# A change to a kernel

A Trainium2 kernel in raw Bass. Each change is traced through the code before it is run; then its result is given, and at the end why.

## The inputs

From the reference program:

~~~python
kernel_name = 'mk_decoder_preln_d1_seqx_r8_4a897d'
~~~

The reference program's inputs, by name, type and shape:

~~~text
x: float32 [32, 64, 512]
ctx_4096: float32 [32, 64, 512]
mask_1x1xSxS2_ff0: float32 [1, 1, 64, 64]
L0_attn_wq: float32 [512, 512]
L0_attn_wk: float32 [512, 128]
L0_attn_wv: float32 [512, 128]
L0_attn_wo: float32 [512, 512]
L0_xattn_Wq: float32 [4096, 512]
L0_xattn_Wk: float32 [1024, 512]
L0_xattn_Wv: float32 [1024, 512]
L0_xattn_Wo: float32 [512, 4096]
L0_xattn_q_norm_w: float32 [128]
L0_xattn_k_norm_w: float32 [128]
L0_ffn_gate_w: float32 [512, 8]
L0_ffn_up_w: float32 [512, 1024]
L0_ffn_down_w: float32 [1024, 512]
L0_ffn_fc1_w: float32 [512, 256]
L0_ffn_fc2_w: float32 [256, 512]
L0_ffn_expert_w: float32 [256, 256]
L0_ffn_ln_gamma: float32 [512]
L0_ffn_ln_beta: float32 [512]
~~~

## The kernel

This version passes the check below. Parts that the changes do not touch are left out, as marked.

~~~python
from contextlib import ExitStack
import numpy as np
import concourse.bass as bass
from concourse import mybir
F32 = mybir.dt.float32
FR = mybir.dt.float32r
BF16 = mybir.dt.bfloat16
ALU = mybir.AluOpType
ACT = mybir.ActivationFunctionType
AX_X = mybir.AxisListType.X
P = 128
D = 512
KC = D // P
SEQ = 64
# ... lines 15 to 17 left out
NT = HALF // P
NSEQ = HALF // SEQ
NG = 8
REP = 4
# ... lines 22 to 29 left out
CHUNKS = NT // 2
USES = 3
TURN = USES * CHUNKS
ACC1 = 4 * NT + 6
ACC3 = NT + 7 * CHUNKS
LEAD = 4
PRING = 4
URING = 6
SRING = 3
W_KV, W_Q, W_O, W_OT = 0, 1024, 3072, 5120
W_H = 4096
PIECES = [(W_KV, 512), (W_KV + 512, 512), (W_Q, 1024), (W_Q + 1024, 1024), (W_O, 1024), (W_O + 1024, 1024)]
N_PIECES = 6 + 6 * NG + 8
N_CONST = 14
# ... lines 44 to 50 stand in the diff
         "*q0 *ctx0 *ctx1 *q1 *ctx2 *ctx3 *q2 *ctx4 *ctx5 *q3 *ctx6 *ctx7 " + SELF_END)
BETWEEN = (FFN + " *ln0 *ln1 latt3 up30 up31 up32 up33 *ln2 *ln3 *ln4 *ln5 *kv0 *kv1 *kv2 *q0 *q1 *ln6 *ln7 *kv3 "
           "*ctx0 *ctx1 *q2 *ctx2 *ctx3 *ctx4 *q3 *ctx5 *ctx6 *ctx7 " + SELF_END)
LAST = FFN + " latt3 up30 up31 up32 up33"
def numbered(names, first):
    return {name.strip("*"): first + n for n, name in enumerate(names.split())
            if name[0] == "*" or name in SELF_END.split()}
# ... lines 58 to 60 left out
A3 = [ffn_numbered(BETWEEN), ffn_numbered(LAST)]
class Count:
    def __init__(self, sem, n0, n1, n2, n3, by=1):
        self.sem, self.n0, self.n1, self.n2, self.n3, self.by = sem, n0, n1, n2, n3, by
class Place:
    def __init__(self, stage, half, turn=None):
        self.stage, self.half, self.turn = stage, half, turn
    def at(self, c, k):
        value = c.n0 + k
        if self.stage > 1:
            value += c.n1
        if self.stage > 2:
            value += NG * c.n2
        value = self.half * (c.by * (c.n1 + NG * c.n2 + c.n3)) + c.by * value
        if self.stage == 2 and c.n2:
            value = self.turn * (c.by * c.n2) + value
        return value
# ... lines 78 to 85 left out
def decoder_block(nc, x_in, ctx_in, mask_in, w_self, w_cross, qn_in, kn_in, w_ffn,
                  f1g_in, expt_in, fc2_in, gamma_in, beta_in, out):
    with ExitStack() as stack:
# ... lines 89 to 93 left out
        def count(name, n0, n1, n2, n3, by=1):
            c = Count(stack.enter_context(nc.semaphore(name)), n0, n1, n2, n3, by)
            if n0:
                credited.append(c)
            return c
# ... lines 99 to 120 left out
        qsq = kspace[:].rearrange("p (t h d) -> p t h d", t=2, h=REP)
# ... lines 122 to 132 left out
        qkss, qkve, qkrs = (sb(n, [P, 2, 2 * REP + 2]) for n in ("qkss", "qkve", "qkrs"))
# ... lines 134 to 136 left out
        q1t = qb[:].rearrange("p (b l r q) -> p b l r q", l=2, r=REP, q=SEQ // 2)
        q2t = qb[:, 0:1024].rearrange("p (t j h q) -> p t j h q", t=2, j=4, h=REP)
# ... lines 139 to 141 left out
        qraw = qb[:, 2048:4096].rearrange("p (t h d) -> p t h d", t=4, h=REP)
# ... lines 143 to 151 left out
        both_hi = w_hi[:, W_OT:W_OT + 1024].rearrange("p (n b q) -> p b n q", b=2, q=SEQ)
        both_lo = w_lo[:, W_OT:W_OT + 1024].rearrange("p (n b q) -> p b n q", b=2, q=SEQ)
# ... lines 154 to 156 left out
        quad = stack.enter_context(nc.psum_tensor("quad", [P, 4, COLS], F32))
# ... lines 158 to 161 left out
        both_ot = ot.rearrange("p b (n q) -> p b n q", q=SEQ)
        const_step = count("const_step", 0, 0, 0, 0)
        causal_made = count("causal_made", 0, 0, 0, 0)
        gsel4_made = count("gsel4_made", 0, 0, 0, 0)
        gaps_clear = count("gaps_clear", 0, 1, 0, 0)
        const_ld, const_made, wqk_made, w23_rdy, w23_hi_done, w23_lo_done, f1g_hi_done, f1g_lo_done = (
            count(n, 0, 0, 0, 0) for n in ("const_ld", "const_made", "wqk_made", "w23_rdy", "w23_hi_done",
                                           "w23_lo_done", "f1g_hi_done", "f1g_lo_done"))
        x_ld = [count(f"x_ld{i}", 0, 1, 0, 0, by=16) for i in range(4)]
        gamma_ld = count("gamma_ld", 0, 0, 0, 1, by=16)
        x_st = [count(f"x_st{i}", 1, 0, 0, 1, by=16) for i in range(NT)]
        ctx_ld = [count(f"ctx_ld{i}", 0, NT // 2, 0, 0, by=16) for i in range(2)]
# ... lines 174 to 176 left out
        zone_clear = count("zone_clear", 0, 0, 0, 0)
        acc_rdy = count("acc_rdy", 1, ACC1, TURN, ACC3)
        acc_free = [count(f"acc_free{i}", 1, ACC1 // 2, TURN // 2, ACC3 // 2) for i in range(2)]
        ctx_hi_done = count("ctx_hi_done", 0, NT, 0, 0)
        ln_bn, ln_aggr, ln_veps, ln_rstd, ln_xn, ln_hi_done = (
            count(n, 0, 2 * NT, 0, NT) for n in ("ln_bn", "ln_aggr", "ln_veps", "ln_rstd", "ln_xn", "ln_hi_done"))
        q_sum = count("q_sum", 2, 0, NT, 0)
        k_sum = count("k_sum", 2, 0, CHUNKS, 0)
        qk_ve, qk_rs, qk_nrm = (count(n, 0, 0, CHUNKS, 0) for n in ("qk_ve", "qk_rs", "qk_nrm"))
        kt_done, sib_done, qt_done = (count(n, 0, 0, CHUNKS, 0) for n in ("kt_done", "sib_done", "qt_done"))
        kbd_done = count("kbd_done", 0, NSEQ, 0, 0)
        vbd_done = count("vbd_done", 0, NSEQ, 0, 0)
        pv_done = count("pv_done", 0, UNITS1, 0, 0)
        ot_rdy = count("ot_rdy", 0, 0, CHUNKS, 0)
        sc_rdy, s_add, s_max, s_sub, s_exp, s_sum, s_rec, s_nrm, pt_rdy, pt_done = (
            count(n, 1, UNITS1, CHUNKS, 0) for n in ("sc_rdy", "s_add", "s_max", "s_sub", "s_exp", "s_sum",
# ... lines 193 to 198 stand in the diff
            count(n, 0, 0, 0, 4 * CHUNKS) for n in ("hsq_done", "ht_hi_done", "ht_lo_done"))
        latt_hi_done = count("latt_hi_done", 0, 0, 0, CHUNKS)
        top_done, route_done, y_bn, y_aggr, y_ve, y_rs, xb_done, x_out = (
            count(n, 0, 0, 0, NT) for n in ("top_done", "route_done", "y_bn", "y_aggr", "y_ve", "y_rs",
                                            "xb_done", "x_out"))
        block = stack.enter_context(nc.Block())
        def use(place, k, j):
# ... lines 206 to 212 left out
        def piece_target(stage_no, n, part):
# ... lines 214 to 218 left out
            up = min(n, 3)
            return (w_hi, w_lo)[part][:, up * 1024:(up + 1) * 1024], 1024
        def evacuated(eng, at, n):
            eng.wait_ge(acc_free[n % 2].sem, at(acc_free[n % 2], n // 2 + 1))
# ... lines 223 to 228 left out
        def by_sequence(columns):
            return columns.rearrange("p (b h q) -> p b h q", b=2, h=REP)
        def by_head(columns):
            return columns.rearrange("p (h b q) -> p b h q", b=2, h=REP)
# ... lines 233 to 241 left out
        def _(sp):
            for c in credited:
                sp.sem_inc(c.sem, c.n0 * c.by)
            def load_constants():
# ... lines 246 to 248 left out
                for h in range(REP):
# ... lines 250 to 325 left out
        def _(pe):
# ... lines 327 to 344 left out
            def project_kv(at, n, m, a_hi, a_lo):
                to = acc_bank(at, n)
                for t in range(2):
                    i = 2 * m + t
                    for k in range(KC):
                        w = slice(W_KV + k * 256, W_KV + (k + 1) * 256)
# ... lines 351 to 354 left out
            def transpose_probs(at, u, buffer):
# ... lines 356 to 359 left out
                pe.wait_ge(pt_done.sem, at(pt_done, u))
# ... lines 361 to 363 left out
            def project_part(at, i, made, h, to, free):
                if h == 0:
                    pe.wait_ge(ot_hi_done.sem, at(ot_hi_done, made))
                    pe.wait_ge(ot_lo_done.sem, at(ot_lo_done, made))
                    pe.wait_ge(y_free.sem, at(y_free, free))
                hi, lo = (blocks(o[:, i % 2, :]) for o in (ot_hi, ot_lo))
                w = slice(W_O + h * D, W_O + (h + 1) * D)
                ins = split_mm(to[:], hi[:, h], lo[:, h], w_hi[:, w], w_lo[:, w], h == 0, h == REP - 1)
                if h == REP - 1:
                    ins.then_inc(y_rdy.sem, 1)
            def project_out(at, i, made):
                for h in range(REP):
                    project_part(at, i, made, h, y[i % 2], i - 1)
# ... lines 377 to 383 left out
            def project_chunk_kv(place, k):
                if k % CHUNKS == 0:
                    pieces_split(place, 6 * (k // CHUNKS) + 1)
                project_kv(*use(place, k, C_KV), k % CHUNKS, cx_hi, cx_lo)
            def project_chunk_q(place, k):
                if k % CHUNKS == 0:
                    pieces_split(place, 6 * (k // CHUNKS) + 3)
# ... lines 391 to 429 left out
            def first_projections():
                for m in range(CHUNKS):
# ... lines 432 to 434 left out
                for n in range(REP):
# ... lines 436 to 458 left out
            def self_attention(half):
                place = Place(1, half)
                at = place.at
                evacuated(pe, at, A1[half]["kv2"])
                evacuated(pe, at, A1[half]["kv3"])
# ... lines 464 to 472 left out
                def scores1(u):
                    b, l = u // 2, u % 2
                    if u in (0, UNITS1 // 2):
                        for n in range(REP):
                            evacuated(pe, at, A1[half][f"q{n + (REP if u else 0)}"])
                    pe.wait_ge(kbd_done.sem, at(kbd_done, b + 1))
                    pe.wait_ge(s_add.sem, at(s_add, u))
                    keys = slice(0, SEQ) if l else slice(0, SEQ // 2)
                    masks = slice(0, SEQ) if l else slice(SEQ // 2, SEQ)
# ... lines 482 to 484 left out
                    for t in range(2):
                        rows = slice(t * SEQ, (t + 1) * SEQ)
# ... lines 487 to 489 left out
                def values1(u):
                    b, l = u // 2, u % 2
                    i = b // 2
                    pe.wait_ge(pt_done.sem, at(pt_done, u + 1))
                    pe.wait_ge(vbd_done.sem, at(vbd_done, b + 1))
                    if u % 4 == 0:
                        pe.wait_ge(ot_lo_done.sem, at(ot_lo_done, i - 1))
                    for k in range(4):
                        to = ot[32 * k:32 * (k + 1), i % 2].rearrange("p (b r l q) -> p b l r q", b=2, r=REP, l=2)
# ... lines 499 to 530 left out
                for h in range(1, REP):
# ... lines 532 to 539 left out
                project_out(at, NT - 1, NT)
                scores2(first, 0)
# ... lines 542 to 544 left out
                scores2(first, 1)
                transpose_probs2(first.at, 0, -2)
                project_chunk_kv(first, 3)
                values2(first, 0, 2)
                project_chunk_q(first, 3)
            def scores2(place, k, after=None):
                at = place.at
                pe.wait_ge(qt_done.sem, at(qt_done, k + 1))
                pe.wait_ge(sib_done.sem, at(sib_done, k + 1))
                pe.wait_ge(s_add.sem, at(s_add, k))
                pe.wait_ge(ot_lo_done.sem, at(ot_lo_done, max(k - 1, 0) if after is None else after))
                for t in range(2):
                    for j in range(4):
                        for i in range(4):
                            rows = slice(32 * i, 32 * (i + 1))
                            first = 32 * (1 - i % 2)
                            for h in range(2):
                                ins = nc.tensor.matmul(
                                    quad[h * SEQ:(h + 1) * SEQ, i, t * SEQ:(t + 1) * SEQ],
                                    q2t[rows, t, j, 2 * h:2 * h + 2, :].rearrange("p h q -> p (h q)"),
                                    k2t[rows, t, j, first:first + SEQ], start=j == 0, stop=j == 3)
                ins.then_inc(sc_rdy.sem, 1)
            def transpose_probs2(at, k, tile):
                pe.wait_ge(s_nrm.sem, at(s_nrm, k + 1))
                pe.wait_ge(y_free.sem, at(y_free, tile + 1))
                for n in range(4):
                    ins = nc.tensor.transpose(y[0][:, n * P:(n + 1) * P], prob[:, k % PRING, n * P:(n + 1) * P],
                                              ident[:])
                ins.then_inc(pt_rdy.sem, 1)
            def values2(place, k, scored):
                at = place.at
                pe.wait_ge(pt_done.sem, at(pt_done, k + 1))
                pe.wait_ge(s_add.sem, at(s_add, scored))
                pe.wait_ge(ot_lo_done.sem, at(ot_lo_done, k))
                for t in range(2):
                    for b in range(2):
                        rows = slice(b * SEQ, (b + 1) * SEQ)
                        probs = probt[rows, k % 2, t * 256:(t + 1) * 256].rearrange("p (l h q) -> p h l q", l=2, h=REP)
                        ins = nc.tensor.matmul(ot[:, b, t * 256:(t + 1) * 256],
                                               kv[rows, 2 * (k % CHUNKS) + t, P:2 * P], probs, start=True, stop=True)
                ins.then_inc(ot_rdy.sem, 1)
            def outputs(place, k, t):
                if t == 0 and k % CHUNKS == 0:
                    pieces_split(place, 5)
                project_out(place.at, 2 * k + t, k + 1)
            def slot(place, k):
                outputs(place, k, 0)
                outputs(place, k, 1)
                scores2(place, k + 2)
                transpose_probs2(place.at, k + 1, 2 * k)
                project_chunk_kv(place, k + 4)
                values2(place, k + 1, k + 3)
                project_chunk_q(place, k + 4)
            def cross_attention(half):
                with nc.Fori(0, NG - 1, engines=bass.OrderedEngineSet([pe.engine]), head_slot={pe.engine: 0}) as turn:
                    for c in range(CHUNKS):
                        slot(Place(2, half, turn), c)
            def last_turn_and_ffn(half):
# ... lines 603 to 605 left out
                def up(q, m):
                    if q == 0 and m in (0, 1, 2):
                        pieces_split(place, m)
                    elif q == 0:
                        pieces_split(place, 7)
                    tokens = slice(q * 256, (q + 1) * 256)
                    to = acc_bank(at, A3[half][f"up{q}{m}"])
                    for f in range(2):
                        for k in range(KC):
                            w = slice(m * 1024 + k * 256 + f * P, m * 1024 + k * 256 + (f + 1) * P)
                            ins = split_mm(to[:, f * 256:(f + 1) * 256], w_hi[:, w], w_lo[:, w],
                                           xn_hi[:, k, tokens], xn_lo[:, k, tokens], k == 0, k == KC - 1)
                    ins.then_inc(acc_rdy.sem, 1)
                def latent(q):
# ... lines 620 to 627 stand in the diff
                        ins.then_inc(acc_rdy.sem, 1)
                def transpose_latent(q):
                    for t in range(2):
                        evacuated(pe, at, A3[half][f"lat{q}{t}"])
                    to = acc_bank(at, A3[half][f"latt{q}"])
                    for l in range(2):
                        for t in range(2):
# ... lines 635 to 637 left out
                def down(q, t):
# ... lines 639 to 642 left out
                    for f in range(INNER // P):
# ... lines 644 to 646 left out
                        w = slice(f * D, (f + 1) * D)
                        split_mm(y[t][:], ht_hi[:, f, t * P:(t + 1) * P], ht_lo[:, f, t * P:(t + 1) * P],
                                 dn_hi[:, w], dn_lo[:, w], f == 0, False)
                    evacuated(pe, at, A3[half][f"latt{q}"])
                    for l in range(2):
                        ins = split_mm(y[t][:], latt_hi[:, l, t * P:(t + 1) * P], latt_lo[:, l, t * P:(t + 1) * P],
                                       w23_hi[:, l, :], w23_lo[:, l, :], False, l == 1)
# ... lines 654 to 659 stand in the diff
                outputs(turn, 0, 0)
                values2(turn, 1, 3)
                outputs(turn, 0, 1)
# ... lines 663 to 689 stand in the diff
                down(0, 1)
                norm(7)
                transpose_latent(1)
                for q in range(1, CHUNKS):
                    for m in range(4):
                        up(q, m)
                    if q + 1 < CHUNKS:
                        latent(q + 1)
# ... lines 698 to 702 left out
                    if q + 1 < CHUNKS:
# ... lines 704 to 714 left out
        def _(act):
            def split_piece(place, n):
                act.wait_ge(w_ld[place.slot(n)], place.landed(n))
                target, width = piece_target(place.stage, n, 0)
                nc.scalar.copy(target, stage[:, place.slot(n), 0:width]).then_inc(w_hi_done, 1)
            def transposed_hi(at, n, target, done):
                act.wait_ge(acc_rdy.sem, at(acc_rdy, n + 1))
                nc.scalar.copy(target, blocks(acc[n % 2])).then_inc(done.sem, 1)
            def exps(at, u, buffer):
                act.wait_ge(s_sub.sem, at(s_sub, u + 1))
                nc.scalar.activation(prob[:, buffer, :], prob[:, buffer, :], ACT.Exp).then_inc(s_exp.sem, 1)
# ... lines 726 to 729 left out
            def evacuate_probs(at, u, buffer):
                act.wait_ge(pt_rdy.sem, at(pt_rdy, u + 1))
                nc.scalar.copy(probt[:, buffer, :], pt[:]).then_inc(pt_done.sem, 1)
            def output_hi(i):
                nc.scalar.copy(by_head(ot_hi[:, i % 2, :]), by_sequence(ot[:, i % 2, :])).then_inc(ot_hi_done.sem, 1)
            def keys_and_values(place, k):
# ... lines 736 to 739 left out
                c = k % CHUNKS
                nc.scalar.copy(kv[:, 2 * c:2 * c + 2, :], whole)
                nc.scalar.activation(ksq[:, k % 2], whole[:, :, 0:P], ACT.Square).then_inc(acc_free[n % 2].sem, 1)
            def queries(place, k, t):
# ... lines 744 to 748 left out
                nc.scalar.copy(qraw[:, 2 * (k % 2) + t], blocks(acc[n % 2]))
                nc.scalar.activation(qsq[:, t], blocks(acc[n % 2]), ACT.Square).then_inc(acc_free[n % 2].sem, 1)
            def first_norm_hi(half, i):
                transposed_hi(Place(1, half).at, A1[half][f"ln{i}"], tile_of(xn_hi, i), ln_hi_done)
            def ctx_hi(half, i):
                transposed_hi(Place(1, half).at, A1[half][f"ctx{i}"], tile_of(cx_hi, i), ctx_hi_done)
            def self_kv(half, m):
                at, n = Place(1, half).at, A1[half][f"kv{m}"]
                act.wait_ge(acc_rdy.sem, at(acc_rdy, n + 1))
                nc.scalar.copy(kv[:, 2 * m:2 * m + 2, :], acc[n % 2][:].rearrange("p (t c) -> p t c", t=2)
                               ).then_inc(acc_free[n % 2].sem, 1)
            def self_queries(half, q):
                at, n = Place(1, half).at, A1[half][f"q{q}"]
                s, r = q // REP, q % REP
# ... lines 763 to 766 left out
            def first_projections():
# ... lines 768 to 770 left out
                for m in range(CHUNKS):
# ... lines 772 to 776 left out
                for n in range(REP):
# ... lines 778 to 782 left out
                    if n == 2:
                        act.wait_ge(const_ld.sem, 16 * N_CONST)
                        nc.scalar.copy(f1g_hi[:], f1g_raw).then_inc(f1g_hi_done.sem, 1)
            def second_projections():
                place = Place(1, 1)
                for n, m in ((0, 0), (1, 0), (2, 1)):
                    act.wait_ge(acc_rdy.sem, Place(3, 0).at(acc_rdy, A3[0][f"up3{m}"] + 1))
# ... lines 790 to 792 left out
                act.wait_ge(acc_rdy.sem, Place(3, 0).at(acc_rdy, A3[0]["up32"] + 1))
# ... lines 794 to 806 left out
                act.wait_ge(y_rdy.sem, place.at(y_rdy, 0))
# ... lines 808 to 817 left out
            def self_attention(half):
                place = Place(1, half)
                at = place.at
                for m in range(2):
                    n = A1[half][f"kt{m}"]
                    act.wait_ge(acc_rdy.sem, at(acc_rdy, n + 1))
                    nc.scalar.copy(kt[:, m * COLS:(m + 1) * COLS], acc[n % 2][:]).then_inc(acc_free[n % 2].sem, 1)
                def spread_values(b):
                    if b == 0:
                        act.wait_ge(zone_clear.sem, 1)
                        evacuated(act, at, A1[half]["kv2"])
                        evacuated(act, at, A1[half]["kv3"])
                    if b >= 4:
                        act.wait_ge(pv_done.sem, at(pv_done, 2 * b - 6))
                    rows = slice((b % 2) * SEQ, (b % 2 + 1) * SEQ)
                    values = kv[rows, b // 2, P:2 * P].rearrange("p (i g d) -> p g i d", i=4, g=2)
                    for g2 in range(2):
                        ins = nc.scalar.copy(own_block(b % 4, g2), values[:, g2])
                    ins.then_inc(vbd_done.sem, 1)
                def copy_scores(u):
                    act.wait_ge(sc_rdy.sem, at(sc_rdy, u + 1))
                    target = seen(u, u % URING).rearrange("p (t g) k -> p t g k", t=2)
                    nc.scalar.copy(target, pair[:, :, :, 0:target.shape[-1]]).then_inc(s_add.sem, 1)
                spread_values(0)
                spread_values(1)
                if half == 0:
                    for l in range(2):
                        act.wait_ge(w23_rdy.sem, l + 1)
                        nc.scalar.copy(w23_hi[:, l, :], y[l][:]).then_inc(w23_hi_done.sem, 1)
# ... lines 847 to 885 left out
                sibling_keys(first.at, 0)
                queries(first, 1, 1)
                exps(first.at, 0, 0)
                keys_and_values(first, 2)
                sibling_keys(first.at, 1)
# ... lines 891 to 893 left out
            def sibling_keys(at, k):
                act.wait_ge(kt_done.sem, at(kt_done, k + 1))
                for i in range(4):
                    o = i ^ 1
                    first = 64 * (1 - i % 2)
                    ins = nc.scalar.copy(k2t[32 * i:32 * (i + 1), :, :, first:first + 32],
                                         k2t[32 * o:32 * (o + 1), :, :, 32:64])
                ins.then_inc(sib_done.sem, 1)
            def evacuate_probs2(at, k):
                act.wait_ge(pt_rdy.sem, at(pt_rdy, k + 1))
                nc.scalar.copy(probt[:, k % 2, :], y[0][:]).then_inc(pt_done.sem, 1)
            def outputs_hi(at, k):
                act.wait_ge(ot_rdy.sem, at(ot_rdy, k + 1))
                act.wait_ge(y_rdy.sem, at(y_rdy, 2 * k))
                nc.scalar.copy(both_hi, both_ot).then_inc(ot_hi_done.sem, 1)
            def out_weights(place, n):
                act.wait_ge(y_rdy.sem, place.at(y_rdy, 0))
                split_piece(place, n)
            def slot(place, k, next_group=True):
# ... lines 913 to 915 left out
                evacuate_probs2(at, k)
                if k == 0:
                    out_weights(place, 5)
                exps(at, k + 1, (k + 1) % PRING)
                keys_and_values(place, k + 3)
                outputs_hi(at, k)
# ... lines 922 to 925 left out
                sibling_keys(at, k + 2)
# ... lines 927 to 930 left out
            def cross_attention(half):
                with act.Fori(0, NG - 1) as turn:
                    for c in range(CHUNKS):
                        slot(Place(2, half, turn), c)
            def last_turn_and_ffn(half):
# ... lines 936 to 938 left out
                def norm_hi(i):
                    transposed_hi(at, A3[half][f"ln{i}"], tile_of(xn_hi, i), ln_hi_done)
                def rectify(q, m):
                    n = A3[half][f"up{q}{m}"]
                    act.wait_ge(acc_rdy.sem, at(acc_rdy, n + 1))
                    if q > 0:
                        act.wait_ge(ht_lo_done.sem, at(ht_lo_done, 4 * q + m - 3))
                    nc.scalar.activation(hsq[:, m, :], acc[n % 2][:], ACT.Relu).then_inc(acc_free[n % 2].sem, 1)
                def hidden_hi(q, m):
                    act.wait_ge(hsq_done.sem, at(hsq_done, 4 * q + m + 1))
                    nc.scalar.copy(ht_hi[:, 2 * m:2 * m + 2, :].rearrange("p f t -> p (f t)"), hsq[:, m, :]
                                   ).then_inc(ht_hi_done.sem, 1)
                def latent_hi(q):
                    n = A3[half][f"latt{q}"]
# ... lines 953 to 990 stand in the diff
                latent_hi(1)
                for q in range(1, CHUNKS):
                    rectify(q, 0)
                    rectify(q, 1)
                    hidden_hi(q, 0)
                    rectify(q, 2)
                    hidden_hi(q, 1)
                    rectify(q, 3)
# ... lines 999 to 1003 left out
                    if q + 1 < CHUNKS:
# ... lines 1005 to 1014 left out
        def _(dve):
            def rest(target, whole, high):
                return nc.vector.tensor_tensor(target, whole, high.bitcast(F32), ALU.subtract)
            def transposed_lo(at, n, hi, lo, done, k):
                dve.wait_ge(done.sem, at(done, k))
                rest(lo, blocks(acc[n % 2]), hi).then_inc(acc_free[n % 2].sem, 1)
# ... lines 1021 to 1049 left out
            def transposed(place, k):
                at = place.at
                dve.wait_ge(qk_nrm.sem, at(qk_nrm, k + 1))
                dve.wait_ge(sc_rdy.sem, at(sc_rdy, k))
                c = k % CHUNKS
                nc.vector.transpose(k2t[:, :, :, 32:64],
                                    kv[:, 2 * c:2 * c + 2, 0:P].rearrange("p t (j d) -> p t j d", j=4)
                                    ).then_inc(kt_done.sem, 1)
                for t in range(2):
                    ins = nc.vector.transpose(q2t[:, t],
                                              qraw[:, 2 * (k % 2) + t].rearrange("p h (j d) -> p j h d", j=4))
                ins.then_inc(qt_done.sem, 1)
# ... lines 1062 to 1065 left out
            def sums(at, u, buffer):
                dve.wait_ge(s_exp.sem, at(s_exp, u + 1))
                nc.vector.tensor_reduce(psum_[:, buffer, :], prob[:, buffer, :].rearrange("p (g k) -> p g k", g=8),
                                        AX_X, ALU.add).then_inc(s_sum.sem, 1)
                dve.wait_ge(s_sum.sem, at(s_sum, u + 1))
                nc.vector.reciprocal(prec[:, buffer, :], psum_[:, buffer, :]).then_inc(s_rec.sem, 1)
            def output_lo(at, i):
                dve.wait_ge(ot_hi_done.sem, at(ot_hi_done, i + 1))
                rest(by_head(ot_lo[:, i % 2, :]), by_sequence(ot[:, i % 2, :]), by_head(ot_hi[:, i % 2, :])
                     ).then_inc(ot_lo_done.sem, 1)
            def update_x(at, i):
                dve.wait_ge(y_rdy.sem, at(y_rdy, i + 1))
# ... lines 1078 to 1088 left out
            def experts_lo():
                for l in range(2):
                    dve.wait_ge(w23_hi_done.sem, l + 1)
                    rest(w23_lo[:, l, :], y[l][:], w23_hi[:, l, :]).then_inc(w23_lo_done.sem, 1)
# ... lines 1093 to 1096 left out
            def first_norm(half, i):
                normalise(Place(1, half).at, 0, i, A1[half][f"ln{i - 2}"] if i >= 2 else None)
            def first_norm_lo(half, i):
                layernorm_lo(Place(1, half).at, 0, A1[half][f"ln{i}"], i)
# ... lines 1101 to 1103 left out
            def first_projections():
                first_statistics(0, 0)
                first_statistics(0, 1)
                for m in range(CHUNKS):
                    first_norm(0, 2 * m)
                    first_norm(0, 2 * m + 1)
                    if m + 1 < CHUNKS:
# ... lines 1111 to 1113 left out
                    if m + 1 < CHUNKS:
# ... lines 1115 to 1130 left out
            def key_squares(place, k):
                before, n = use(place, k, C_KV)
                evacuated(dve, before, n)
                nc.vector.tensor_reduce(qkss[:, k % 2, 2 * REP:], ksq[:, k % 2], AX_X, ALU.add).then_inc(k_sum.sem, 1)
            def query_squares(place, k, t):
                before, n = use(place, k, C_Q + t)
                evacuated(dve, before, n)
                nc.vector.tensor_reduce(qkss[:, k % 2, t * REP:(t + 1) * REP], qsq[:, t], AX_X, ALU.add
# ... lines 1139 to 1144 left out
            def scale_chunk(at, k):
                dve.wait_ge(qk_rs.sem, at(qk_rs, k + 1))
                c = k % CHUNKS
                for t in range(2):
                    keys = kv[:, 2 * c + t, 0:P]
                    nc.vector.scalar_tensor_tensor(keys, keys, qkrs[:, k % 2, 2 * REP + t:2 * REP + t + 1], wrow[:],
# ... lines 1151 to 1153 left out
                nc.vector.tensor_tensor(q, q, spread(qkrs[:, k % 2, 0:2 * REP], 2 * REP, HD2), ALU.mult
                                        ).then_inc(qk_nrm.sem, 1)
            def self_attention(half):
                at = Place(1, half).at
                def spread_keys(b):
                    if b == 0:
                        dve.wait_ge(gsel4_made.sem, 1)
                        evacuated(dve, at, A1[half]["kt0"])
                        evacuated(dve, at, A1[half]["kt1"])
# ... lines 1163 to 1180 left out
                def updated(i):
                    dve.wait_ge(y_rdy.sem, at(y_rdy, i + 1))
                    nc.vector.tensor_tensor(x[:, i, :], self_y(i)[:], x[:, i, :], ALU.add).then_inc(y_free.sem, 1)
# ... lines 1184 to 1193 left out
                def second_norm_lo(i):
                    before, n = lx(half, i)
                    dve.wait_ge(ln_hi_done.sem, at(ln_hi_done, NT + i + 1))
                    rest(tile_of(xn_lo, i), blocks(acc[n % 2]), tile_of(xn_hi, i)).then_inc(acc_free[n % 2].sem, 1)
                for w in range(UNITS1 + 4):
# ... lines 1199 to 1206 left out
                    if w >= 15 and w % 4 == 3:
                        updated((w - 15) // 4)
# ... lines 1209 to 1219 left out
                updated(6)
# ... lines 1221 to 1234 left out
                updated(7)
# ... lines 1236 to 1242 left out
                sums(first.at, 0, 0)
# ... lines 1244 to 1247 left out
            def outputs_lo(at, k):
                dve.wait_ge(ot_hi_done.sem, at(ot_hi_done, k + 1))
                rest(both_lo, both_ot, both_hi).then_inc(ot_lo_done.sem, 1)
            def weights_lo(place, n):
# ... lines 1252 to 1255 left out
                rest(low, stage[:, place.slot(n), 0:width], high).then_inc(w_lo_done, 1)
            def slot(place, k):
# ... lines 1258 to 1261 left out
                sums(at, k + 1, (k + 1) % PRING)
                outputs_lo(at, k)
# ... lines 1264 to 1273 left out
            def cross_attention(half):
                with dve.Fori(0, NG - 1) as turn:
                    for c in range(CHUNKS):
                        slot(Place(2, half, turn), c)
            def last_turn_and_ffn(half):
                turn = Place(2, half, NG - 1)
                at = Place(3, half).at
                def norm(i):
                    normalise(at, 0, i, A3[half][f"ln{i - 2}"] if i >= 2 else None)
                def updated(i):
                    update_x(turn.at, i)
                def final_statistics(i):
                    dve.wait_ge(y_free.sem, turn.at(y_free, i + 1))
                    statistics(at, 0, i)
                def norm_lo(i):
                    layernorm_lo(at, 0, A3[half][f"ln{i}"], i)
                def square(q, m):
                    evacuated(dve, at, A3[half][f"up{q}{m}"])
                    nc.vector.tensor_tensor(hsq[:, m, :], hsq[:, m, :], hsq[:, m, :], ALU.mult
                                            ).then_inc(hsq_done.sem, 1)
                def hidden_lo(q, m):
                    dve.wait_ge(ht_hi_done.sem, at(ht_hi_done, 4 * q + m + 1))
                    rest(ht_lo[:, 2 * m:2 * m + 2, :].rearrange("p f t -> p (f t)"), hsq[:, m, :],
                         ht_hi[:, 2 * m:2 * m + 2, :].rearrange("p f t -> p (f t)")).then_inc(ht_lo_done.sem, 1)
                def latent(q):
                    for t in range(2):
                        n = A3[half][f"lat{q}{t}"]
                        i = 2 * q + t
                        dve.wait_ge(acc_rdy.sem, at(acc_rdy, n + 1))
                        carry_wait_dve()
                        nc.vector.max(top8[:, t, :], acc[n % 2][:, LAT:LAT + NE]).then_inc(top_done.sem, 1)
                        dve.wait_ge(top_done.sem, at(top_done, i + 1))
                        nc.vector.tensor_tensor(route[:, t:t + 1], top8[:, t, 0:1], top8[:, t, 1:2], ALU.add
                                                ).then_inc(route_done.sem, 1)
                        dve.wait_ge(route_done.sem, at(route_done, i + 1))
                        nc.vector.tensor_scalar(latn[:, t, :], acc[n % 2][:, 0:LAT], route[:, t:t + 1], None, ALU.mult
                                                ).then_inc(acc_free[n % 2].sem, 1)
                def latent_lo(q):
                    n = A3[half][f"latt{q}"]
                    dve.wait_ge(latt_hi_done.sem, at(latt_hi_done, q + 1))
                    rest(latt_lo[:].rearrange("p l t -> p (l t)"), acc[n % 2][:],
                         latt_hi[:].rearrange("p l t -> p (l t)")).then_inc(acc_free[n % 2].sem, 1)
                def result(i):
# ... lines 1317 to 1319 left out
                    dve.wait_ge(y_rdy.sem, at(y_rdy, i + 1))
# ... lines 1321 to 1336 left out
                masked_scores(turn.at, 1)
                row_max(turn.at, 1, 1)
                scale_chunk(turn.at, 2)
                sums(turn.at, 1, 1)
                outputs_lo(turn.at, 0)
                transposed(turn, 2)
                key_squares(turn, 3)
# ... lines 1344 to 1398 stand in the diff
                norm_lo(6)
                result(0)
                norm_lo(7)
                latent_lo(1)
                result(1)
                for q in range(1, CHUNKS):
                    square(q, 0)
                    square(q, 1)
                    hidden_lo(q, 0)
                    square(q, 2)
                    hidden_lo(q, 1)
                    square(q, 3)
                    hidden_lo(q, 2)
                    hidden_lo(q, 3)
                    if q + 1 < CHUNKS:
                        latent(q + 1)
# ... lines 1415 to 1431 left out
                    if q + 1 < CHUNKS:
# ... lines 1433 to 1442 left out
        def _(pool):
            def split_piece(place, n):
                pool.wait_ge(w_hi_done, place.piece(n)[1] + 1)
                high, width = piece_target(place.stage, n, 0)
                low, _ = piece_target(place.stage, n, 1)
                nc.gpsimd.tensor_tensor(low, stage[:, place.slot(n), 0:width], high.bitcast(F32), ALU.subtract
                                        ).then_inc(w_lo_done, 1)
            def rsqrt(target, source, width):
                return nc.gpsimd.tensor_tensor(target, source, mhalf[:, 0:width], ALU.pow)
            def layernorm_rstd(at, first, i):
                pool.wait_ge(ln_veps.sem, at(ln_veps, first + i + 1))
                rsqrt(rstd[:, i:i + 1], veps[:, i:i + 1], 1).then_inc(ln_rstd.sem, 1)
            def subtract_max(at, u, buffer):
                pool.wait_ge(s_max.sem, at(s_max, u + 1))
                pr = prob[:, buffer, :].rearrange("p (g k) -> p g k", g=8)
                nc.gpsimd.tensor_tensor(pr, pr, spread(pmax[:, buffer, :], 8, SEQ), ALU.subtract
                                        ).then_inc(s_sub.sem, 1)
            def normalise_probs(at, u, buffer):
                pool.wait_ge(s_rec.sem, at(s_rec, u + 1))
                pr = prob[:, buffer, :].rearrange("p (g k) -> p g k", g=8)
                nc.gpsimd.tensor_tensor(pr, pr, spread(prec[:, buffer, :], 8, SEQ), ALU.mult).then_inc(s_nrm.sem, 1)
# ... lines 1464 to 1482 left out
            def masks():
                made(nc.gpsimd.memset(causal[:], 0.0))
                for r in range(REP):
# ... lines 1486 to 1494 left out
            def first_projections():
                place = Place(1, 0)
                at = place.at
                layernorm_rstd(at, 0, 0)
                layernorm_rstd(at, 0, 1)
                split_piece(place, 0)
                split_piece(place, 1)
                for i in range(2, NT):
                    layernorm_rstd(at, 0, i)
# ... lines 1504 to 1506 left out
            def norm_rsqrt(at, k):
                pool.wait_ge(qk_ve.sem, at(qk_ve, k + 1))
                rsqrt(qkrs[:, k % 2, :], qkve[:, k % 2, :], 2 * REP + 2).then_inc(qk_rs.sem, 1)
            def self_attention(half):
# ... lines 1511 to 1523 left out
                for v in range(UNITS1 + 1):
# ... lines 1525 to 1530 left out
                    if v >= 17 and v % 4 == 1:
                        layernorm_rstd(at, NT, (v - 17) // 4)
                for i in (4, 5, 6):
                    layernorm_rstd(at, NT, i)
# ... lines 1535 to 1537 left out
                layernorm_rstd(at, NT, 7)
                subtract_max(first.at, 0, 0)
                normalise_probs(first.at, 0, 0)
                norm_rsqrt(first.at, 2)
            def slot(place, k, next_group=True):
# ... lines 1543 to 1546 left out
                subtract_max(at, k + 1, (k + 1) % PRING)
                if k == 0:
                    split_piece(place, 5)
                normalise_probs(at, k + 1, (k + 1) % PRING)
# ... lines 1551 to 1554 left out
            def cross_attention(half):
                with pool.Fori(0, NG - 1) as turn:
                    for c in range(CHUNKS):
                        slot(Place(2, half, turn), c)
            def last_turn_and_ffn(half):
                turn = Place(2, half, NG - 1)
                place = Place(3, half)
                at = place.at
                slot(turn, 0, next_group=False)
# ... lines 1564 to 1585 stand in the diff
                    nc.gpsimd.tensor_tensor(x[:, i, :], x[:, i, :], beta[:], ALU.add).then_inc(xb_done.sem, 1)
                def result_rsqrt(i):
                    pool.wait_ge(y_ve.sem, at(y_ve, i + 1))
                    rsqrt(yrs[:, i % 2:i % 2 + 1], yve[:, i % 2:i % 2 + 1], 1).then_inc(y_rs.sem, 1)
                for i in range(NT):
                    beta_added(i)
                for i in range(4):
                    result_rsqrt(i)
                if half == 0:
                    later = Place(1, 1)
                    layernorm_rstd(later.at, 0, 0)
                    layernorm_rstd(later.at, 0, 1)
                result_rsqrt(4)
                result_rsqrt(5)
                if half == 0:
                    for n in range(3):
                        split_piece(later, n)
                    for i in range(2, 6):
                        layernorm_rstd(later.at, 0, i)
# ... lines 1605 to 1608 left out
                if half == 0:
                    layernorm_rstd(later.at, 0, 6)
                    layernorm_rstd(later.at, 0, 7)
# ... lines 1612 to 1617 left out
def kernel(**inputs):
# ... lines 1619 to 1625 left out
    wq = by_partition(a["L0_attn_wq"]).reshape(P, KC, NG, REP, HD1).transpose(0, 1, 3, 2, 4)
    wkv = np.concatenate([by_partition(a["L0_attn_wk"]), by_partition(a["L0_attn_wv"])], axis=2)
    wo = a["L0_attn_wo"].reshape(NG, REP, HD1, D).transpose(0, 2, 1, 3)
    w_self = np.concatenate([flat(wkv), flat(wq), flat(wo)], axis=1)
    cross = []
    for g in range(NG):
        kv = slice(g * HD2, (g + 1) * HD2)
        qs = slice(g * REP * HD2, (g + 1) * REP * HD2)
# ... lines 1634 to 1640 left out
    up = by_partition(a["L0_ffn_up_w"]).reshape(P, KC, 4, 256).transpose(2, 0, 1, 3).reshape(4, P, 1024)
    w_ffn = np.concatenate([down, up])
# ... lines 1643 to 1665 left out
~~~

## The check

Each version is built for the chip and then run in the instruction-level simulator with its race detector on. The run must end, and the outputs must be finite and agree with the reference within bounds. A version can fail by a data race, a semaphore race, a deadlock, NaN or inf, wrong values, a read of memory that it has not written, or a refusal by the build. The simulator fills memory that was never written with NaN and refuses most reads of bytes that still belong to an earlier tile.

## Change 1, to the kernel above

~~~diff
--- before.py
+++ after.py
@@ -44,7 +44,7 @@
 C_KV, C_Q = 0, 1
 EARLY = {name: n for n, name in enumerate(
     ["lx5", "lx6", (1, C_KV), (1, C_Q), (1, C_Q + 1), (2, C_KV), (2, C_Q), (2, C_Q + 1), "lx7"])}
-FFN = ("ln0 ln1 lat00 lat01 ln2 ln3 up00 up01 latt0 ln4 ln5 up02 up03 lat10 lat11 ln6 ln7 latt1 "
+FFN = ("ln0 ln1 lat00 lat01 up00 ln2 ln3 up01 latt0 ln4 up02 up03 ln5 lat10 lat11 ln6 ln7 latt1 "
        "up10 up11 up12 up13 lat20 lat21 latt2 up20 up21 up22 up23 lat30 lat31")
 SELF_END = "kt0 kt1 q4 q5 q6 q7 lx0 lx1 lx2 lx3 lx4 ckv cq0 cq1"
 FIRST = ("*ln0 *ln1 *kv0 *ln2 *ln3 *kv1 *ln4 *ln5 *kv2 *ln6 *ln7 *kv3 "
@@ -193,6 +193,7 @@
                                                      "s_rec", "s_nrm", "pt_rdy", "pt_done"))
         ot_hi_done = count("ot_hi_done", 0, NT, CHUNKS, 0)
         ot_lo_done = count("ot_lo_done", 2, NT, CHUNKS, 0)
+        ot_hi_half, ot_lo_half = (count(n, 0, 0, 0, CHUNKS - 1) for n in ("ot_hi_half", "ot_lo_half"))
         y_rdy = count("y_rdy", 1, NT, NT, NT)
         y_free = count("y_free", 2, NT, NT, NT)
         hsq_done, ht_hi_done, ht_lo_done = (
@@ -620,8 +621,7 @@
                     for t in range(2):
                         to = acc_bank(at, A3[half][f"lat{q}{t}"])
                         token = slice((2 * q + t) * P, (2 * q + t + 1) * P)
-                        for b in range(2):
-                            evacuated(pe, at, A3[half][f"ln{2 * q + b}"])
+                        evacuated(pe, at, A3[half][f"ln{2 * q + t}"])
                         for k in range(KC):
                             ins = split_mm(to[:, 0:LAT + NE], xn_hi[:, k, token], xn_lo[:, k, token],
                                            f1g_hi[:, k, :], f1g_lo[:, k, :], k == 0, k == KC - 1)
@@ -654,6 +654,13 @@
                     ins.then_inc(y_rdy.sem, 1)
                 def norm(i):
                     layernorm_tile(at, A3[half][f"ln{i}"], 0, i)
+                def output_half(k, t):
+                    if t == 0:
+                        pe.wait_ge(ot_hi_half.sem, at(ot_hi_half, k))
+                        pe.wait_ge(ot_lo_half.sem, at(ot_lo_half, k))
+                        project_out(turn.at, 2 * k, k)
+                    else:
+                        project_out(turn.at, 2 * k + 1, k + 1)
                 transpose_probs2(turn.at, 1, -2)
                 scores2(turn, 2)
                 pe.wait_ge(pt_done.sem, turn.at(pt_done, 2))
@@ -663,27 +670,28 @@
                 transpose_probs2(turn.at, 2, 0)
                 norm(0)
                 pe.wait_ge(pt_done.sem, turn.at(pt_done, 3))
-                outputs(turn, 1, 0)
-                values2(turn, 2, 3)
+                output_half(1, 0)
+                scores2(turn, 3)
+                output_half(1, 1)
+                values2(turn, 2, 4)
                 norm(1)
-                outputs(turn, 1, 1)
                 latent(0)
-                scores2(turn, 3, after=3)
-                outputs(turn, 2, 0)
+                transpose_probs2(turn.at, 3, 2)
+                up(0, 0)
+                pe.wait_ge(pt_done.sem, turn.at(pt_done, 4))
+                output_half(2, 0)
+                values2(turn, 3, 4)
                 norm(2)
-                outputs(turn, 2, 1)
-                transpose_probs2(turn.at, 3, 4)
+                output_half(2, 1)
                 norm(3)
-                up(0, 0)
-                values2(turn, 3, 4)
+                output_half(3, 0)
                 up(0, 1)
                 transpose_latent(0)
-                outputs(turn, 3, 0)
+                output_half(3, 1)
                 norm(4)
-                outputs(turn, 3, 1)
-                norm(5)
                 up(0, 2)
                 up(0, 3)
+                norm(5)
                 latent(1)
                 down(0, 0)
                 norm(6)
@@ -953,38 +961,47 @@
                     act.wait_ge(acc_rdy.sem, at(acc_rdy, n + 1))
                     nc.scalar.copy(latt_hi[:].rearrange("p l t -> p (l t)"), acc[n % 2][:]).then_inc(latt_hi_done.sem, 1)
                 slot(turn, 0, next_group=False)
+                def half_hi(k, t):
+                    act.wait_ge(ot_rdy.sem, turn.at(ot_rdy, k + 1))
+                    act.wait_ge(y_rdy.sem, turn.at(y_rdy, 2 * k + t - 1))
+                    n = slice(REP * t, REP * (t + 1))
+                    nc.scalar.copy(both_hi[:, :, n], both_ot[:, :, n]
+                                   ).then_inc((ot_hi_done if t else ot_hi_half).sem, 1)
                 evacuate_probs2(turn.at, 1)
+                split_piece(place, 0)
                 exps(turn.at, 2, 2)
-                split_piece(place, 0)
-                outputs_hi(turn.at, 1)
+                half_hi(1, 0)
+                half_hi(1, 1)
                 evacuate_probs2(turn.at, 2)
                 norm_hi(0)
+                sibling_keys(turn.at, 3)
                 split_piece(place, 1)
+                exps(turn.at, 3, 3)
+                half_hi(2, 0)
                 norm_hi(1)
-                sibling_keys(turn.at, 3)
-                outputs_hi(turn.at, 2)
+                half_hi(2, 1)
+                evacuate_probs2(turn.at, 3)
                 split_piece(place, 2)
-                exps(turn.at, 3, 3)
+                rectify(0, 0)
+                half_hi(3, 0)
                 norm_hi(2)
                 split_piece(place, 3)
-                evacuate_probs2(turn.at, 3)
+                half_hi(3, 1)
                 norm_hi(3)
                 split_piece(place, 4)
                 split_piece(place, 5)
-                rectify(0, 0)
-                outputs_hi(turn.at, 3)
                 rectify(0, 1)
                 latent_hi(0)
                 split_piece(place, 6)
-                norm_hi(4)
                 act.wait_ge(y_rdy.sem, at(y_rdy, 0))
                 split_piece(place, 7)
-                norm_hi(5)
+                norm_hi(4)
                 hidden_hi(0, 0)
                 hidden_hi(0, 1)
                 rectify(0, 2)
                 hidden_hi(0, 2)
                 rectify(0, 3)
+                norm_hi(5)
                 hidden_hi(0, 3)
                 norm_hi(6)
                 norm_hi(7)
@@ -1344,55 +1361,66 @@
                 query_squares(turn, 3, 0)
                 query_squares(turn, 3, 1)
                 variance(turn.at, 3)
+                def half_lo(k, t):
+                    n = slice(REP * t, REP * (t + 1))
+                    if t == 0:
+                        dve.wait_ge(ot_hi_half.sem, at(ot_hi_half, k))
+                    else:
+                        dve.wait_ge(ot_hi_done.sem, turn.at(ot_hi_done, k + 1))
+                    rest(both_lo[:, :, n], both_ot[:, :, n], both_hi[:, :, n]
+                         ).then_inc((ot_lo_done if t else ot_lo_half).sem, 1)
                 masked_scores(turn.at, 2)
                 row_max(turn.at, 2, 2)
                 updated(0)
                 final_statistics(0)
                 sums(turn.at, 2, 2)
+                half_lo(1, 0)
                 norm(0)
                 scale_chunk(turn.at, 3)
-                outputs_lo(turn.at, 1)
+                half_lo(1, 1)
+                transposed(turn, 3)
                 updated(1)
                 final_statistics(1)
-                norm(1)
-                transposed(turn, 3)
-                norm_lo(0)
-                norm_lo(1)
-                updated(2)
-                final_statistics(2)
-                outputs_lo(turn.at, 2)
-                latent(0)
-                updated(3)
-                norm(2)
                 masked_scores(turn.at, 3)
                 row_max(turn.at, 3, 3)
+                norm_lo(0)
+                updated(2)
+                norm(1)
+                sums(turn.at, 3, 3)
+                norm_lo(1)
+                half_lo(2, 0)
+                latent(0)
+                half_lo(2, 1)
+                final_statistics(2)
+                norm(2)
+                updated(3)
                 final_statistics(3)
-                sums(turn.at, 3, 3)
+                updated(4)
                 norm(3)
-                updated(4)
+                norm_lo(2)
+                half_lo(3, 0)
                 final_statistics(4)
-                norm_lo(2)
                 updated(5)
+                half_lo(3, 1)
+                norm_lo(3)
                 final_statistics(5)
-                norm_lo(3)
+                square(0, 0)
                 norm(4)
-                outputs_lo(turn.at, 3)
-                norm(5)
-                square(0, 0)
+                updated(6)
+                final_statistics(6)
                 square(0, 1)
                 latent_lo(0)
-                updated(6)
+                updated(7)
+                norm(5)
+                final_statistics(7)
                 norm_lo(4)
-                updated(7)
-                norm_lo(5)
                 hidden_lo(0, 0)
                 hidden_lo(0, 1)
-                final_statistics(6)
                 square(0, 2)
                 hidden_lo(0, 2)
-                final_statistics(7)
                 norm(6)
                 square(0, 3)
+                norm_lo(5)
                 hidden_lo(0, 3)
                 norm(7)
                 latent(1)
@@ -1564,22 +1592,23 @@
                 subtract_max(turn.at, 2, 2)
                 layernorm_rstd(at, 0, 0)
                 normalise_probs(turn.at, 2, 2)
+                pool.wait_ge(qk_nrm.sem, turn.at(qk_nrm, 4))
                 split_piece(place, 0)
                 layernorm_rstd(at, 0, 1)
+                subtract_max(turn.at, 3, 3)
+                normalise_probs(turn.at, 3, 3)
                 split_piece(place, 1)
                 layernorm_rstd(at, 0, 2)
                 split_piece(place, 2)
-                subtract_max(turn.at, 3, 3)
                 layernorm_rstd(at, 0, 3)
-                normalise_probs(turn.at, 3, 3)
                 split_piece(place, 3)
                 layernorm_rstd(at, 0, 4)
+                split_piece(place, 4)
                 layernorm_rstd(at, 0, 5)
-                split_piece(place, 4)
                 split_piece(place, 5)
+                layernorm_rstd(at, 0, 6)
                 split_piece(place, 6)
                 split_piece(place, 7)
-                layernorm_rstd(at, 0, 6)
                 layernorm_rstd(at, 0, 7)
                 def beta_added(i):
                     pool.wait_ge(ln_xn.sem, at(ln_xn, i + 1))
~~~

### Trace

1. Hunks in order.
 - FFN is reordered: `up00` moves to index 4, `ln2` to 5, `ln3` to 6, `ln4` to 9, `ln5` to 12. This affects the `acc` banks and the `acc_rdy`/`acc_free` numbers.
 - New semaphores `ot_hi_half`, `ot_lo_half`, with `n3 = CHUNKS - 1`.
 - `latent` on PE waits for one `ln` per tile.
 - PE gets `output_half` and a new tail order: `scores2(turn, 3)` before `values2(turn, 2, 4)`, an earlier `transpose_probs2(turn.at, 3, 2)`, an earlier `up(0, 0)`.
 - ACT gets `half_hi`, reading half of `both_ot` (PSUM) into half of `both_hi`, plus a new order.
 - DVE gets `half_lo`, reading the same halves, plus a new order.
 - Pool waits for `qk_nrm` 4 and normalises chunk 3 earlier.

2. Does the FFN order match issue order on PE? PE issues norm 0, norm 1, latent 0, up00, norm 2, norm 3, up01, latt0, norm 4, up02, up03, norm 5, latent 1, norm 6, norm 7, latt1. The string reads ln0 ln1 lat00 lat01 up00 ln2 ln3 up01 latt0 ln4 up02 up03 ln5 lat10 lat11 ln6 ln7 latt1. These agree, and the prefix is still 18 names, so later numbers stand.

3. Do the half counters meet? CHUNKS is 4, so n3 = 3. `Place(3, half).at` gives k for half 0 and 3 + k for half 1. `half_hi(1,0)`, `(2,0)`, `(3,0)` make increments 1, 2, 3, and `half_lo(k, 0)` waits for k. `ot_hi_done` rises only for t = 1, still once per chunk. `output_half(k, 0)` adds the half waits and asks only `made = k`; t = 1 asks k + 1. The counts close.

4. Are the halves the right bytes? `values2` writes `ot[:, b, t*256:(t+1)*256]`; with q = 64 that is n = 4t..4t+3, exactly `slice(REP*t, REP*(t+1))`. On the SBUF side n has step 128, so tile t occupies 512 columns from 512t, which matches one tile's operand in `project_part`.

5. Can `half_hi(k, t)` overwrite an operand still in use? The old half belongs to tile 2k - 2 + t, whose completion is `at(y_rdy, 2k + t - 1)`, exactly the wait written. Example: `half_hi(2,1)` waits for 4, so tile 3 is out. PE had waited for the old low half before that tile, and the DVE write of `both_lo` follows ACT. Closed.

6. Scores against `ot`: the waits of `scores2` on `ot_lo_done` and of `values2` on `s_add` suggest sharing; the allocation of `ot` is left out. Now `scores2(turn, 3)` asks `ot_lo_done` 2 (chunk 1 read), `values2(turn, 2, 4)` asks `s_add` 4 (scores 3 read), and `values2(turn, 3, 4)` asks `ot_lo_done` 3. Every handover holds. For `y[0]`, `transpose_probs2(turn.at, 3, 2)` asks tile 2 updated, and `pt_done` 4 precedes `output_half(2, 0)`.

7. Is there a cycle through chunk 3?
 - Pool passes `qk_nrm` 4 once DVE runs `scale_chunk(3)`. Before that come `sums(2)`, `half_lo(1,0)` and `norm(0)`, whose Pool inputs precede the wait.
 - DVE `transposed(turn, 3)` feeds ACT `sibling_keys(turn.at, 3)`, then PE scores 3, DVE `masked_scores`, Pool `subtract_max`, ACT `exps(3)`, DVE `sums(3)`, Pool `normalise_probs(3)`.
 - Between those, DVE needs `updated(2)` (tile 2, issued before scores 3), `norm_lo(0)` (already copied high) and `norm(1)` (rstd 1, before `subtract_max(3)` on Pool).
 - `norm_lo(1)` comes after `sums(3)` and needs ACT `half_hi(2,0)`, which needs `values2(turn, 2, 4)`, already enabled.
 No cycle there.

8. Later bank waits: up00 (4) needs lat00 (2); ln3 (6) needs `rectify(0,0)`; latt0 (8) needs `norm_lo(3)`; up02 (10) needs `latent_lo(0)`; ln5 (12) needs `rectify(0,2)`. ACT's `act.wait_ge(y_rdy.sem, at(y_rdy, 0))` needs tile 7, which PE issues before norm 4, and `norm_hi(4)` stands after it. `norm(i)` always follows `norm_lo(i-2)`: 4 after 2, 5 after 3, 6 after 4, 7 after 5. It moves.

9. Early `rectify(0, 0)`: where `hsq` lies is left out, so any alias cannot be checked. PE still issues up00 before `values2(3)`, as before. `hidden_hi(0, 0)` stays after the tile-7 wait, so a `W_H` region at 4096 does not meet live output weights. The per-tile wait in `latent` covers its token slice, and both waits precede `up(0, 0)`.

10. Do ACT and DVE now meet in one PSUM bank? `both_ot[:, :, n]` takes both values of b, and each b holds 512 fp32 columns, one 2 KiB bank. Thus t = 0 and t = 1 are column halves of the same two banks, on the same partitions. Formerly `outputs_lo` waited for the whole of `outputs_hi`. Now ACT issues `half_hi(1, 0)` then `half_hi(1, 1)` adjacently. The first increments `ot_hi_half`, releasing DVE's `half_lo(1, 0)`. The second waits only for `ot_rdy` 2 and `y_rdy` at 2, that is, tile 1 finished; neither depends on `half_lo(1, 0)`.

11. Does anything else separate them? DVE before `half_lo(1,0)` has `sums(2)`, needing `exps(2)`, which ACT issued earlier. If DVE is ready and tile 1 is out, both read the two banks together. Chunk 2 repeats it: DVE's `half_lo(2,0)` follows `norm_lo(1)`, released by `norm_hi(1)`, directly after which ACT issues `half_hi(2,1)`. Again no wait orders the two. The Trainium skill's PSUM page states that ScalarE and VectorE reads of one bank and quadrant collide, read against read and at disjoint columns included, and that hardware does not arbitrate. This does not close.

12. Weighing: counters, bytes, handovers and engine order all hold. What stays open is an unordered ACT/DVE pair on the same `ot` banks, first in chunk 1. It depends on the check treating two reads as a bank conflict; if it looks only at pairs with a write, the version should pass. The forecast is a PSUM bank conflict between `half_hi(1, 1)` and `half_lo(1, 0)`, held with moderate confidence.

Verdict before the run: it fails with a data race (chance of passing: 46 in 100).

### Result

The version failed with a data race.

~~~text
PsumBankConflict: PSUM bank conflict (core 0): Activation READ(quad) and the earlier DVE READ(quad) both use PSUM bank 4, partitions 0-31, and nothing orders them: the earlier instruction is DVE instruction #813 and engine Activation is only synchronized with DVE instructions through #805.
Prior Instruction I-9552 : DVE TensorTensor wait:S[ot_hi_half]>=1 out=[dt.float32r@w_lo_set+5120:[[6144, 128], [64, 2], [128, 4], [1, 64]]] in=[dt.float32@quad_set+1024:[[2048, 128], [512, 2], [1, 256]], dt.float32@w_hi_set+5120:[[6144, 128], [64, 2], [128, 4], [1, 64]]] op=AluOpType.subtract  update:S[ot_lo_half]++1
Current Instruction I-7820 : ACT TensorCopy wait:S[y_rdy]>=67 out=[dt.float32r@w_hi_set+5632:[[6144, 128], [64, 2], [128, 4], [1, 64]]] in=[dt.float32@quad_set+1280:[[2048, 128], [512, 2], [1, 256]]]  update:S[ot_hi_done]++1
~~~

## Trying a fix

Steps 10 and 11 found this. The earlier instruction, DVE #813, I-9552, is `half_lo(1, 0)`, reading from quad_set+1024; the current I-7820 is ACT's `half_hi(1, 1)`, waiting only for y_rdy 67 and reading from quad_set+1280. ACT must wait for `ot_lo_half`, in every chunk.

~~~diff
--- before.py
+++ after.py
@@ -965,4 +965,6 @@
                     act.wait_ge(ot_rdy.sem, turn.at(ot_rdy, k + 1))
                     act.wait_ge(y_rdy.sem, turn.at(y_rdy, 2 * k + t - 1))
+                    if t == 1:
+                        act.wait_ge(ot_lo_half.sem, at(ot_lo_half, k))
                     n = slice(REP * t, REP * (t + 1))
                     nc.scalar.copy(both_hi[:, :, n], both_ot[:, :, n]
~~~

ACT's second half now follows DVE's first half in chunks 1 to 3, and DVE's second half already follows ACT's. No cycle appears: `half_lo(k, 0)` needs exps(2), or `norm_hi(1)` and exps(3), or `norm_hi(2)`, all issued by ACT before `half_hi(k, 1)`. The count is k, plus 3 in half 1. The remaining risk is a second fault in the wide reordering, such as an alias of `hsq` in left-out lines. Chance of passing: 80 in 100.

The patched version passed the check.

The pass, not repeated on a chip, confirms the missing wait and that it makes no cycle. The patch cures the fault in chunks 1 to 3 and gives up the overlap of ACT's second copy with DVE's first; the reordering stays. "Waiting only for y_rdy 67" is too narrow: `act.wait_ge(ot_rdy.sem, turn.at(ot_rdy, k + 1))` stands before it. "ACT must wait" is too strict, since an order the other way round, DVE's first half after ACT's second, would also keep the two reads apart. "In every chunk" is too wide, since chunk 0 still goes through `slot`, which does not split the copy. The risk named for `hsq` rests on left-out lines, and the check met no fault there.

## Why change 1 failed

Two engines on one PSUM bank and quadrant must be ordered, even for two reads. The message and the Trainium skill's PSUM page agree; the page measured such ScalarE and VectorE reads colliding and mostly returning wrong data, so on a chip results are at risk. Before the change `outputs_lo` waited for the whole `outputs_hi`, and the next `outputs_hi` waited for `values2`, itself behind `ot_lo_done`.

The trace in hindsight. Steps 10 and 11 decided it, and named the pair that the message prints.

Step 1 is false where it lists "`ln4` to 9" among the names that move: in the old string `ln4` also stood at 9. The names that it leaves out are `up02`, from 11 to 10, and `up03`, from 12 to 11. Nothing later rests on this.

The result settles step 12's doubt: the check does count two reads of one bank as a conflict. It also bears out step 4's 512-column offset, 5632 − 5120.

Steps 6 and 9 rested on left-out lines, the allocation of `ot` and of `hsq`; the message now places this `ot` read in `quad`. Step 11's second site, chunk 2, is covered in the patched version by the same new wait, since it applies for each `k` from 1 to 3.

To carry over. When a PSUM evacuation done by two engines in turn is split into column halves, check that some chain of waits orders the first engine's second half and the other engine's first half, in either direction, whenever both touch the same bank and quadrant, even if both only read.
